# A change to a kernel

A Trainium2 kernel in raw Bass. Each change is traced through the code before it is run; then its result is given, and at the end why.

## The inputs

From the reference program:

~~~python
kernel_name = 'mk_hybrid_d1_jaxref_r8_8713a9'
~~~

The reference program's inputs, by name, type and shape:

~~~text
L0_attn_a_x: float32 [8, 256, 128]
L0_attn_a_Wq: float32 [128, 128]
L0_attn_a_bq: float32 [128]
L0_attn_a_Wk: float32 [128, 128]
L0_attn_a_bk: float32 [128]
L0_attn_a_Wv: float32 [128, 128]
L0_attn_a_bv: float32 [128]
L0_attn_a_Wo: float32 [128, 128]
L0_attn_a_bo: float32 [128]
L0_attn_b_W_K: float32 [16, 64, 128]
L0_attn_b_W_Q: float32 [16, 64, 128]
L0_attn_b_W_V: float32 [16, 64, 128]
L0_attn_b_W_O: float32 [128, 1024]
L0_ffn_centroids: float32 [8, 128]
L0_ffn_ln_g: float32 [8, 128]
L0_ffn_ln_b: float32 [8, 128]
L0_ffn_w1: float32 [8, 512, 128]
L0_ffn_b1: float32 [8, 512]
L0_ffn_w2: float32 [8, 128, 512]
L0_ffn_b2: float32 [8, 128]
~~~

## The kernel

This version passes the check below. Parts that the changes do not touch are left out, as marked.

~~~python
from contextlib import ExitStack
import concourse.bass as bass
from concourse import mybir
F32 = mybir.dt.float32
BF16 = mybir.dt.bfloat16
I32 = mybir.dt.int32
ALU = mybir.AluOpType
ACT = mybir.ActivationFunctionType
AX = mybir.AxisListType
P = 128
NB = 8
L = 256
T = L // P
NT = NB * T
# ... lines 15 to 19 left out
ISCALE_A = float(DHA) ** -0.5
NU = NT // 4
# ... lines 22 to 24 left out
CHUNK = 2 * NB * P
PRODS = 3
PAIRED = (((0, 0), (2, 0), (4, 0), (6, 0)), ((1, 0), (3, 0), (5, 0), (7, 0), (0, 1)))
ROUNDS = NB // 2
# ... lines 29 to 32 left out
NPAIR = HB // 2
STEPS = NPAIR // 2
# ... lines 35 to 38 left out
NE = 8
F = 512
FC = F // P
NTOK = NB * L
GT = 4
NG = NT // GT
PASS = ((0, 1, 2, 3), (0, 1, 2), (3,))
PTOK = tuple(len(g) * GT * P for g in PASS)
NSLOT = tuple((n + NE * (P - 1)) // P for n in PTOK)
NDYN = tuple(n - NE for n in NSLOT)
S0 = (0, NSLOT[0], NSLOT[0] + NSLOT[1], sum(NSLOT))
D0 = (0, NDYN[0], NDYN[0] + NDYN[1])
START = (0, 0, PTOK[1])
RUN = ((S0[0], S0[1]), (S0[1], S0[3]))
NDMAX = max(NDYN)
# ... lines 54 to 60 stand in the diff
C_SLOT = C_UPTO + NE * NE
C_NEXT = C_SLOT + NDMAX
C_FULL = C_NEXT + NDMAX
C_TOKEN = C_FULL + JMAX
C_PART = C_TOKEN + NT
C_REGION = C_PART + 1
C_COLS = C_REGION + 2 * GT * NE
def constants():
# ... lines 69 to 81 left out
    c[:, C_TOKEN:C_TOKEN + NT] = r[:, None] + P * (n // NB) + L * (n % NB)
    c[:, C_PART] = r
# ... lines 84 to 96 left out
def view(tile, offset, dims, rows=P):
    step = tile[:].ap[0][0]
    return bass.AP(tile, offset, [[step, rows]] + [list(d) for d in dims])
# ... lines 100 to 105 left out
    def after(self, ins):
        self.n += 1
        assert self.n <= self.per
        ins.then_inc(self.sem, 1)
        self.eng.wait_ge(self.sem, self.base + self.n)
# ... lines 111 to 113 left out
def hybrid_layer(nc, x_in, w_a, wo_a, b_a, bo_a, w_b, wo_b, cent, w1, w2, b2, sel_in, const, out):
    ctx = ExitStack()
    with ctx:
# ... lines 117 to 122 left out
        ps = ctx.enter_context(nc.psum_tensor("ps", [P, 8 * 512], F32))
        wide = ps
        bank = [ps[:, (5 + i) * 512:(6 + i) * 512] for i in range(3)]
        cst = sb("cst", [P, C_COLS])
        ident = cst[:, C_ID:C_ID + P]
# ... lines 128 to 140 left out
        vT = sb("vT", [P, NB * W_A])
        vsum = sb("vsum", [P, NB])
# ... lines 143 to 152 left out
        wring = [pv[:, i * WP:(i + 1) * WP] for i in range(WR)]
        w2s = sb("w2s", [P, NE * FC * D])
        b2s = sb("b2s", [P, NE * D])
        before = sb("before", [P, P], BF16)
# ... lines 157 to 164 left out
        both = sb("both", [P, NT])
# ... lines 166 to 185 left out
        past = sb("past", [P, NDMAX * NE])
        owner_f = sb("owner_f", [P, NDMAX])
        own_w2 = sb("own_w2", [P, NDMAX], I32)
        own_wp = sb("own_wp", [P, NDMAX], I32)
        step_r = sb("step_r", [P, NE])
        step_v = sb("step_v", [P, NE])
        past2 = sb("past2", [P, NDMAX * NE])
        first_f = sb("first_f", [P, NDMAX])
        first_r = sb("first_r", [P, NDMAX], I32)
        past3 = sb("past3", [P, NDMAX * NE])
        valid = sb("valid", [P, NDMAX])
        skip = sb("skip", [P, S0[3]])
        xs = [pv[:, WR * WP + i * ROW:WR * WP + (i + 1) * ROW] for i in range(XR)]
        xsT = [pv[:, XS_AT + i * P:XS_AT + (i + 1) * P] for i in range(2)]
        hT = [pv[:, WR * WP + XR * ROW + i * F:WR * WP + XR * ROW + (i + 1) * F] for i in range(2)]
        ys = [pv[:, XS_AT + (2 + i) * P:XS_AT + (3 + i) * P] for i in range(YR)]
        dest = [sb(f"dest{i}", [P, 1], I32) for i in range(YR)]
        xs_dram = nc.dram_tensor("sorted_in", (NE * NTOK, ROW), F32, kind="Internal").ap()
        x_dram = nc.dram_tensor("after_ffn", (NTOK, D), F32, kind="Internal").ap()
# ... lines 205 to 215 left out
        (a_ve, a_rs, a_xn, a_xT, a_xTs, a_proj, a_qkv, a_p, a_s, a_lm, a_e, a_w, a_ex, a_pv, a_sum, a_y,
         a_x, a_vs, a_df, a_z) = sems("a_", "ve rs xn xT xTs proj qkv p s lm e w ex pv sum y x vs df z")
        in_f, in_b, in_r, filled, in_back = sems("", "in_f in_b in_r filled in_back")
        (n_ve, n_rs) = sems("n_", "ve rs")
        (f_ve, f_rs, f_cf, f_vh, f_res, f_vT, f_vTs, f_aff, f_oh, f_am, f_ea, f_al, f_rank, f_row, f_hs, f_total,
         f_tab, f_sent, f_tx, f_xs, f_h, f_ha, f_hv, f_y, f_ys) = sems(
            "f_", "ve rs cf vh res vT vTs aff oh am ea al rank row hs total tab sent tx xs h ha hv y ys")
        f_ld, f_wl = [sem(f"f_ld{i}") for i in range(XR)], [sem(f"f_wl{i}") for i in range(WR)]
        f_st = [sem(f"f_st{i}") for i in range(YR)]
        (b_w, b_xn, b_xT, b_xTs, b_j, b_qk, b_vp, b_v, b_s, b_mx, b_e, b_r, b_n, b_t, b_pa, b_pd, b_pv,
         b_z, b_o, b_x) = sems("b_", "w xn xT xTs j qk vp v s mx e r n t pa pd pv z o x")
        own_ln, own_sm, own_sum, own_f = sems("own_", "ln sm sum f")
# ... lines 228 to 232 left out
        def slot(m):
            q = sum(m >= S0[i] for i in (1, 2))
            return q, m - S0[q]
# ... lines 236 to 244 left out
        def w1_of(m):
            s = slot(m)[1]
            return (wps, s * WP) if s < NE else (wring[dyn(m) % WR], 0)
        def depth(m):
            return 2 if slot(m)[0] == 0 else 1
        jb = wide[:, 4 * 512:5 * 512]
        wb_ = [wide[:, i * 512:(i + 1) * 512] for i in range(5)]
        aff_at = ((2 * 512, 6 * 512, 2 * 512, 6 * 512), 4 * (5 * 512,))
        rank_at = ((7 * 512, 3 * 512, 7 * 512, 3 * 512), 4 * (5 * 512,))
        total_at = (0, 5 * 512 + 64, 5 * 512 + 64)
        def turned_ps(m):
            return (bank[0], wb_[2])[m % 2] if m < S0[1] else wb_[1]
        def hid_act(m):
            return ((bank[1], wb_[3]) if m < S0[1] else (wb_[2], wb_[3]))[m % 2]
        def hid_dve(m):
            return ((bank[2], wb_[4]) if m < S0[1] else (wb_[4], bank[2]))[m % 2]
        def y_ps(m):
            return wb_[m % 2 if m < S0[1] else 0][:, 0:D]
        def at(b, j):
            return (b + j // STEPS, j % STEPS)
        def nth(n):
            return n[0] * STEPS + n[1]
        def ok(n):
            return not isinstance(n[0], int) or 0 <= n[0] < NB
        def all_steps(step, lead, tail):
            for i in range(-lead, NB * STEPS + tail):
                step(*at(0, i))
        def group_at(n):
            return divmod(nth(n) - 2 * STEPS - 1, 2 * STEPS)
        def place_of(k, p):
            return p if k == 0 else p % GT // 2 * NB + p // GT * 2 + p % 2
        def p_at(n, x, hh, t):
            return ((n[1] % 2 * 2 + x) * 2 + hh) * BLOCKS * P + t * P
        def m_at(n, x):
            return (n[1] % 2 * 2 + x) * 2 * T
        def some(b):
            return not isinstance(b, int) or 0 <= b < NB
        def least(b, n):
            return b if not isinstance(b, int) else min(b, n)
        def batch_at(place):
            return place % ROUNDS * 2 + place // ROUNDS
# ... lines 286 to 296 left out
        def _(sp):
# ... lines 298 to 302 left out
            sp.dma_start(cst[:], const).then_inc(in_c, 16)
# ... lines 304 to 319 left out
            def slots(q):
                def load(m):
                    s = m - S0[q]
                    need(sp, f_ys, max(m - XR + 1, 0))
                    src = xs_dram[s * NTOK + START[q]:s * NTOK + START[q] + P, :] if s < NE else \
                        xs_dram[bass.ds(at_r[s - NE], P), :]
                    sp.dma_start(xs[m % XR][:], src).then_inc(f_ld[m % XR], 16)
                def load_w(d):
                    before = [m for m in range(S0[3]) if slot(m)[1] >= NE and dyn(m) == D0[q] + d - WR]
                    need(sp, f_ha, before[0] + 1 if before else 0)
                    need(sp, f_hv, before[0] + 1 if before else 0)
                    place = (D0[q] + d) % WR
                    sp.dma_start(wring[place][:], w1[:, bass.ds(at_w[d], WP)]).then_inc(f_wl[place], 16)
                sp.wait_ge(f_sent, (NT if q == 0 else 2 * NT - GT if q == 1 else 2 * NT) * 16)
                for m in range(S0[q], S0[q] + NE):
                    load(m)
                sp.wait_ge(f_tab, q + 1)
                at_r = loaded(first_r, NDYN[q], mybir.EngineType.SP, NE * NTOK - P)
                at_w = loaded(own_wp, NDYN[q], mybir.EngineType.SP, (NE - 1) * WP)
                for d in range(min(WR, NDYN[q])):
                    load_w(d)
                for s in range(NE, NSLOT[q]):
                    load(S0[q] + s)
                    if s - NE >= WR:
                        load_w(s - NE)
            slots(0)
            wait_all(sp, f_st, S0[1])
            bv = x_dram.rearrange("(b t p) d -> t p b d", p=P, t=T)
            for i, (lo, hi) in enumerate(RELOAD):
                for t in range(T):
                    sp.dma_start(xr[:, t * NB + lo:t * NB + hi, :], bv[t][:, lo:hi, :]).then_inc(in_x[i], 16)
            slots(1)
            slots(2)
            wait_all(sp, f_st, S0[3])
        @block.gpsimd
        def _(pool):
            nc.gpsimd.memset(mhalf[:], -0.5)
            nc.gpsimd.memset(view(kT, 0, [[W_A, NB], [1, P]]), 0.0)
            nc.gpsimd.memset(view(vT, 0, [[W_A, NB], [1, P]]), 0.0)
# ... lines 359 to 361 left out
            for u in range(NU):
# ... lines 363 to 365 left out
            own = Own(pool, own_sum, 1)
            def add_up(r):
                own.turn(r)
# ... lines 369 to 371 left out
                own.after(nc.gpsimd.tensor_tensor(view(sum4, 0, [[4 * P, 2], [1, 4 * P]]),
# ... lines 373 to 385 left out
            def dispatch(k, g, tiles=range(GT)):
                n = k * NG + g + 1
                pool.wait_ge(f_row, n)
                pool.wait_ge(f_vh, n)
                pool.wait_ge(f_res, n)
                pool.wait_ge(f_al, n)
                for i in tiles:
# ... lines 393 to 396 left out
            def give_back(m, place):
                q = m % YR
                pool.wait_ge(f_ys, m + 1)
                nc.gpsimd.indirect_dma_start(
                    out=place, out_offset=bass.IndirectOffsetOnAxis(ap=dest[q][:, 0:1], axis=0),
# ... lines 402 to 409 left out
            def powers_b(q):
                lo, n = RELOAD[q][0], RELOAD[q][1] - RELOAD[q][0]
                pool.wait_ge(n_ve, q + 1)
                nc.gpsimd.tensor_tensor(view(rstd, lo, [[NB, T], [1, n]]), view(veps, lo, [[NB, T], [1, n]]),
                                        view(mhalf, 0, [[n, T], [1, n]]), ALU.pow).then_inc(n_rs, 1)
            def divide(b, j):
                n = (b, j)
                for x in range(2):
                    pool.wait_ge(b_r, 2 * nth(n) + x + 1)
                    for t in range(T):
                        px = view(pb, p_at(n, x, 0, t), [[BLOCKS * P, 2], [1, (t + 1) * P]])
                        last = nc.gpsimd.tensor_tensor(
                            px, px, view(prec, m_at(n, x) + t * 2, [[1, 2], [0, (t + 1) * P]]), ALU.mult)
# ... lines 423 to 435 left out
            wait_all(pool, f_ld, S0[1])
            powers_b(0)
            powers_b(1)
            all_steps(step, 0, 0)
            dispatch(1, NG - 2, range(1, GT))
# ... lines 441 to 447 stand in the diff
                    dispatch(1, NG - 1, [i])
        @block.scalar
        def _(act):
            def turned(u):
                act.wait_ge(a_xT, u + 1)
# ... lines 453 to 462 left out
            def sum_values():
                act.wait_ge(a_qkv, 3 * NU)
                for b in range(NB):
# ... lines 466 to 474 left out
            nc.scalar.copy(before[:], cst[:, C_BEFORE:C_BEFORE + P])
            nc.scalar.copy(region[:], cst[0:1, C_REGION:C_COLS]).then_inc(in_r, 1)
# ... lines 477 to 479 left out
            for u in range(NU):
                projected(u, 0)
                projected(u, 1)
                if u + 1 < NU:
                    turned(u + 1)
                projected(u, 2)
# ... lines 486 to 499 stand in the diff
                need(act, f_aff, n)
                nc.scalar.copy(vTt[:], bank[k][:]).then_inc(f_vTs, 1)
            def exps(k, g):
                act.wait_ge(f_am, k * NG + g + 1)
                nc.scalar.activation(ea[:, g * GT:(g + 1) * GT], arg[:, g * GT:(g + 1) * GT],
                                     ACT.Exp).then_inc(f_ea, 1)
            def normed(m):
                tile, c = w1_of(m)
                act.wait_ge(f_tx, m + 1)
                need(act, f_h, m - 1)
                if slot(m)[1] >= NE:
                    act.wait_ge(f_wl[dyn(m) % WR], landed(dyn(m), WR) + 16)
                nc.scalar.activation(xsT[m % 2][:], turned_ps(m)[:, 0:P], ACT.Identity,
                                     bias=tile[:, c + F + FC + 1:c + F + FC + 2],
                                     scale=tile[:, c + F + FC:c + F + FC + 1]).then_inc(f_xs, 1)
            def hidden(m):
# ... lines 516 to 518 left out
                for c in (0, 1):
                    last = nc.scalar.activation(hT[m % 2][:, c * P:(c + 1) * P], hid_act(m)[:, c * P:(c + 1) * P],
                                                ACT.Relu, bias=tile[:, b + F + c:b + F + c + 1])
                last.then_inc(f_ha, 1)
            def ffn(k):
                lo, hi = RUN[k]
                normed(lo)
                normed(lo + 1)
                for m in range(lo, hi):
# ... lines 528 to 538 stand in the diff
                    residual(0, g)
                    turned_v(0, g)
                if g > 0:
# ... lines 542 to 556 stand in the diff
                c = (2 * x + hh) * BLOCKS * P
                nc.scalar.copy(pT[:, c:c + BLOCKS * P], bank[hh][:, 0:BLOCKS * P]).then_inc(b_pa, 1)
            def copy_v(n, i):
                act.wait_ge(b_vp, nth(n) + 3)
                c = (i % 2 * HB + i // 2 * 8) * DHB
                nc.scalar.copy(vb[:, c:c + 8 * DHB], bank[2][:]).then_inc(b_v, 1)
            def step(b, j):
                n, n1 = (b, j), at(b, j + 1)
                bv = b + j // 2
                h, d = group_at(n)
                if ok(n):
                    copy_p(n, 0, 1)
                    copy_p(n, 0, 0)
# ... lines 570 to 581 stand in the diff
                    residual(1, h)
            act.wait_ge(f_sent, NT * 16)
            all_steps(step, 3, 0)
            ffn(1)
        @block.tensor
        def _(pe):
# ... lines 588 to 621 left out
            def expand(i):
# ... lines 623 to 630 left out
                for h in range(2):
                    rows = slice(64 * h, 64 * (h + 1))
# ... lines 633 to 636 left out
            def out_a(r):
# ... lines 638 to 640 left out
                if k % 2 == 0:
                    need(pe, a_x, r // 2 - 1)
                    nc.tensor.matmul(wide[:, o_bank(r):o_bank(r) + 512], view(cst, C_ID, [[0, P]], rows=1),
# ... lines 644 to 661 left out
            for u in range(NU):
                project(u)
                if u + 2 < NU:
# ... lines 665 to 673 left out
            pe.wait_ge(a_qkv, 3 * NU)
# ... lines 675 to 682 left out
            def turn_v(k, g):
                pe.wait_ge(f_vh, k * NG + g + 1)
                need(pe, f_vTs, k * NG + g)
                for i in range(GT):
                    t = g * GT + i
                    last = nc.tensor.transpose(bank[k][:, i * P:(i + 1) * P], pack[:, t * ROW:t * ROW + D], ident)
                last.then_inc(f_vT, 1)
            def affinity(k, g):
                pe.wait_ge(f_vTs, k * NG + g + 1)
                for i in range(GT):
                    c = aff_at[k][g] + i * NE
                    last = nc.tensor.matmul(wide[:, c:c + NE], vTt[:, i * P:(i + 1) * P], cent_s[:], start=True, stop=True)
                last.then_inc(f_aff, 1)
# ... lines 696 to 714 left out
            def totals(q):
                pe.wait_ge(f_hs, (NG, 2 * NG - 1, 2 * NG)[q])
                for h in PASS[q]:
                    last = nc.tensor.matmul(wide[:, total_at[q]:total_at[q] + NE], ones_bf[:],
# ... lines 719 to 721 left out
            def turn_x(m):
                pe.wait_ge(f_ld[m % XR], landed(m, XR) + 16)
                need(pe, f_xs, m + 1 - depth(m))
                nc.tensor.transpose(turned_ps(m)[:, 0:P], xs[m % XR][:, 0:D], ident).then_inc(f_tx, 1)
# ... lines 726 to 734 left out
            def output(m, at_e):
# ... lines 736 to 739 left out
                for c in range(FC):
                    w = w2s[:, s * F + c * D:s * F + (c + 1) * D] if s < NE else \
                        w2s[:, bass.ds(at_e[s - NE] + c * D, D)]
                    last = nc.tensor.matmul(y_ps(m), hT[m % 2][:, c * P:(c + 1) * P], w, start=c == 0, stop=c == FC - 1)
                last.then_inc(f_y, 1)
            def ffn(k):
                lo, hi = RUN[k]
                at_e = []
# ... lines 748 to 759 stand in the diff
                        turn_x(m + 2)
                    if m > lo:
                        q, s = slot(m - 1)
                        if s == NE - 2:
                            pe.wait_ge(f_tab, q + 1)
                            at_e = loaded(own_w2, NDYN[q], mybir.EngineType.PE, (NE - 1) * F)
                        output(m - 1, at_e)
                output(hi - 1, at_e)
            pe.wait_ge(a_x, NU)
            pe.wait_ge(in_r, 1)
            pe.wait_ge(in_f, 4 * 16)
# ... lines 771 to 779 stand in the diff
                pe.wait_ge(b_xn, b + 1)
                need(pe, b_pa, 3 * STEPS * b - 6)
                for t in range(T):
                    last = nc.tensor.transpose(bank[1][:, t * P:(t + 1) * P], xn[:, t * D:(t + 1) * D], ident)
                last.then_inc(b_xT, 1)
# ... lines 785 to 798 left out
            def out_proj_b(n):
                need(pe, b_z, nth(n))
                if ok(n):
# ... lines 802 to 807 left out
            def scores_b(n, x):
                pe.wait_ge(b_qk, 2 * nth(n) + x + 1)
                need(pe, b_e, 2 * nth(n) + x - 1)
                r = (n[1] % 2 * 2 + x) * 2 * L
                for t in range(T):
                    for hh in range(2):
                        rows = slice(hh * DHB, (hh + 1) * DHB)
                        c = (2 * x + hh) * 512 + t * P
# ... lines 816 to 820 left out
            def turn_p(n, x):
                pe.wait_ge(b_n, 2 * nth(n) + x + 1)
                for hh in (1, 0):
                    if x == 1:
                        pe.wait_ge(b_pa, 3 * nth(n) + 2 - hh)
                    elif hh == 1:
# ... lines 827 to 830 left out
                        if n[1] == 2:
                            need(pe, b_xTs, least(n[0] + 2, NB))
# ... lines 833 to 841 left out
                    for c in range(BLOCKS):
                        o = p_at(n, x, hh, c)
                        last = nc.tensor.transpose(bank[hh][:, c * P:(c + 1) * P], pb[:, o:o + P], ident)
                    last.then_inc(b_t, 1)
            def values_b(n):
                pe.wait_ge(b_pa, 3 * nth(n) + 3)
                pe.wait_ge(b_pd, nth(n) + 1)
                pe.wait_ge(b_v, least(nth(n) + 3, NB * STEPS))
                need(pe, b_z, nth(n))
                for x in range(2):
                    for kt in range(T):
                        for hh in range(2):
                            c = (2 * x + hh) * BLOCKS * P + kt * 2 * P
                            v = (kt * HB + 2 * (2 * n[1] + x) + hh) * DHB
                            last = nc.tensor.matmul(bank[2][hh * DHB:(hh + 1) * DHB, x * L + kt * P:(x + 1) * L],
# ... lines 857 to 859 left out
            def step(b, j):
                n, n1, n2 = (b, j), at(b, j + 1), at(b, j + 2)
                bv = b + j // 2
                if ok(n1):
                    scores_b(n1, 0)
                    scores_b(n1, 1)
                if ok(n):
                    turn_p(n, 0)
                if ok(n2):
                    project_qk(n2, 0)
                if some(bv) and j != 1 or some(b) and j == 1:
                    project_v(n, bv, (j + 2) % STEPS)
                if ok(n):
                    turn_p(n, 1)
                if ok(n2):
                    project_qk(n2, 1)
                h, d = group_at(n)
                if 0 <= h < NG - 1 and d == 3:
                    pe.wait_ge(b_pa, 3 * nth(n) + 3)
                    turn_v(1, h)
                if 0 <= h < NG - 1 and d == 4:
                    pe.wait_ge(b_pd, nth(n) + 1)
                    affinity(1, h)
# ... lines 883 to 887 left out
                if j == 1 and some(b + 1):
                    turn_xb(b + 1)
                if j == 0 and some(b - 1):
                    out_proj_b(n)
                if ok(n):
                    values_b(n)
            pe.wait_ge(f_ys, S0[1])
# ... lines 895 to 898 left out
        def _(dve):
            def xtile(b, t):
                return xres[:, bass.ds((t * NB + b) * D, D)]
            def statistics(tiles, cols, done):
                for t in tiles:
                    last = nc.vector.bn_stats(stat[:, t * 6:(t + 1) * 6], xres[:, t * D:(t + 1) * D])
                lno.after(last)
                for t in tiles:
                    last = nc.vector.bn_aggr(mv[:, t * 2:(t + 1) * 2], stat[:, t * 6:(t + 1) * 6])
                lno.after(last)
                lo = tiles[0]
# ... lines 910 to 913 left out
            def norm_a(u):
                dve.wait_ge(a_rs, u + 1)
                need(dve, a_xT, u - 1)
                for i in range(4):
                    n = 4 * u + i
                    c = u % 2 * UL + i * D
                    last = nc.vector.tensor_scalar(xn[:, c:c + D], xres[:, n * D:(n + 1) * D], mv[:, 2 * n:2 * n + 1],
                                                   rstd[:, n:n + 1], ALU.subtract, ALU.mult)
                last.then_inc(a_xn, 1)
            def products(t, c):
# ... lines 924 to 927 left out
                for g in range(2):
# ... lines 929 to 933 left out
                    nc.vector.tensor_tensor(view(prod, i % PRODS * CHUNK + g * 4 * 2 * P, dve_out),
                                            view(qT, u * UL, [[P, 4]] + pairs + [[1, P]]),
                                            view(kT, window(t, 4 * g, off), dve_k), ALU.mult).then_inc(a_p, 1)
# ... lines 937 to 953 left out
            def weights(t):
# ... lines 955 to 957 left out
                smo.after(nc.vector.scalar_tensor_tensor(zall[:], e0, float(L), wide[:, t * 512:t * 512 + P], ALU.mult,
# ... lines 959 to 961 left out
                nc.vector.tensor_tensor(w, w, view(zinv, 0, [[0, n + 1], [1, P]]), ALU.mult).then_inc(a_w, 1)
            def weigh_values(i):
# ... lines 964 to 968 left out
                for s in (4 * c, 4 * c + 2) if c < 2 else range(8, rest(t) + 1):
                    o, w = r % RP * 2 * SLOTS * P + s * P, e_bank(i) + (s - 4 * c) * P
                    if c < 2:
                        off = OFFS[t][s]
                        last = nc.vector.tensor_tensor(view(pv, o, [[SLOTS * P, 2], [P, 2], [1, P]]),
                                                       view(wide, w, [[512, 2], [P, 2], [1, P]]),
                                                       view(vT, window(t, 2 * k, off),
                                                            [[W_A, 2], [off - OFFS[t][s + 1], 2], [1, P]]), ALU.mult)
                    else:
                        v = view(vsum, 2 * k, [[1, 2], [0, P]]) if s == rest(t) else \
                            view(vT, window(t, 2 * k, OFFS[t][s]), [[W_A, 2], [1, P]])
                        last = nc.vector.tensor_tensor(view(pv, o, [[SLOTS * P, 2], [1, P]]),
                                                       view(wide, w, [[512, 2], [1, P]]), v, ALU.mult)
                last.then_inc(a_pv, 1)
            def residual_a(u):
                r = 2 * u + 1
                dve.wait_ge(a_y, r + 1)
                xu = xres[:, u * UL:(u + 1) * UL]
                nc.vector.tensor_tensor(xu, xu, wide[:, o_bank(r):o_bank(r) + UL], ALU.add).then_inc(a_x, 1)
# ... lines 988 to 991 left out
            for u in range(NU):
                if u + 1 < NU:
# ... lines 994 to 1006 left out
            dve.wait_ge(a_qkv, 3 * NU)
            dve.wait_ge(a_vs, 1)
            for r in range(NR):
                for c in range(3):
                    weigh_values(3 * r + c)
                if r == 1:
                    differences(1)
                if r == 2:
# ... lines 1015 to 1021 stand in the diff
                return tile[:, lo * NE:(lo + n) * NE].rearrange("p (t e) -> p t e", e=NE)
            def means(k, g):
                lo = g * GT
                for t in range(lo, lo + GT):
                    x = place_of(k, t) * D
                    last = nc.vector.bn_stats(stat[:, t * 6:(t + 1) * 6], xres[:, x:x + D])
                fo.after(last)
                for t in range(lo, lo + GT):
                    last = nc.vector.bn_aggr(fmv[:, t * 2:(t + 1) * 2], stat[:, t * 6:(t + 1) * 6])
                fo.after(last)
            def spread(g):
                lo = g * GT
                var = view(fmv, 2 * lo + 1, [[2, GT]])
                one, two = vv[:, 2 * lo:2 * lo + GT], vv[:, 2 * lo + GT:2 * lo + 2 * GT]
                fo.after(nc.vector.tensor_scalar(one, var, EPS, None, ALU.add))
# ... lines 1037 to 1043 stand in the diff
                dve.wait_ge(f_rs, k * NG + g + 1)
                nc.vector.tensor_tensor(both[:, own], r1, r2, ALU.mult)
                nc.vector.tensor_scalar(plus[:, own], r1, 1.0, None, ALU.add)
                fo.after(nc.vector.scalar_tensor_tensor(shift[:, own], view(fmv, 2 * lo, [[2, GT]]), -1.0, r1,
# ... lines 1048 to 1059 stand in the diff
                aff = view(wide, aff_at[k][g], [[NE, GT], [1, NE]])
                fo.after(nc.vector.tensor_reduce(amax[:, own], aff, AX.X, ALU.max))
                fo.after(nc.vector.tensor_tensor(experts_of(pick, lo, GT), aff, view(amax, lo, [[1, GT], [0, NE]]),
# ... lines 1063 to 1071 stand in the diff
                dve.wait_ge(f_oh, k * NG + g + 1)
                with nc.allow_low_precision(reason="counts of at most GT, exact in bfloat16"):
                    nc.vector.tensor_reduce(hsum[:, g * NE:(g + 1) * NE], view(onehot, lo * NE, [[1, NE], [NE, GT]]),
                                            AX.X, ALU.add).then_inc(f_hs, 1)
# ... lines 1076 to 1082 stand in the diff
                fo.after(nc.vector.tensor_tensor(experts_of(pick, lo, GT), view(wide, rank_at[k][g], [[NE, GT], [1, NE]]),
# ... lines 1084 to 1130 stand in the diff
                need(dve, f_st[q], landed(m, YR))
                t = xs[m % XR]
                b2e = b2s[:, s * D:(s + 1) * D] if s < NE else b2s[:, bass.ds(at_e[s - NE] // FC, D)]
                nc.vector.tensor_tensor(dest[q][:], t[:, 2 * D + 1:ROW], skip[:, m:m + 1], ALU.max)
                fo.after(nc.vector.scalar_tensor_tensor(t[:, D:2 * D], b2e, t[:, 2 * D:2 * D + 1], t[:, D:2 * D],
                                                        ALU.mult, ALU.add))
            def hidden(m):
# ... lines 1138 to 1140 left out
                for c in (2, 3):
                    last = nc.vector.tensor_scalar(hT[m % 2][:, c * P:(c + 1) * P],
                                                   hid_dve(m)[:, (c - 2) * P:(c - 1) * P],
                                                   tile[:, b + F + c:b + F + c + 1], 0.0, ALU.add, ALU.max)
                last.then_inc(f_hv, 1)
            def finish(m):
                dve.wait_ge(f_y, m + 1)
                t = xs[m % XR]
                nc.vector.scalar_tensor_tensor(ys[m % YR][:], y_ps(m), t[:, 2 * D:2 * D + 1], t[:, D:2 * D], ALU.mult,
                                               ALU.add).then_inc(f_ys, 1)
            def ffn(k):
                lo, hi = RUN[k]
                at_e = []
                for m in range(lo, hi):
                    q, s = slot(m)
                    if s == NE:
# ... lines 1157 to 1196 stand in the diff
            dve.wait_ge(in_b, 2 * 16)
            nc.vector.tensor_scalar(wb[:, 0:HB * DHB], wb[:, 0:HB * DHB], float(DHB) ** -0.5, None,
                                    ALU.mult).then_inc(b_w, 1)
            def statistics_b(q):
                lo, hi = RELOAD[q]
                dve.wait_ge(in_x[q], 48)
                statistics([t * NB + b for t in range(T) for b in range(lo, hi)], [[NB, T], [1, hi - lo]], n_ve)
            def norm_b(b):
                need(dve, b_xT, b)
                dve.wait_ge(n_rs, 1 if b == 0 else 2 if b < 4 else 3 if b < 6 else 4)
                for t in range(T):
                    last = nc.vector.tensor_scalar(xn[:, t * D:(t + 1) * D], xtile(b, t),
                                                   mv[:, bass.ds((t * NB + b) * 2, 1)],
                                                   rstd[:, bass.ds(t * NB + b, 1)], ALU.subtract, ALU.mult)
# ... lines 1211 to 1225 left out
            def scored(n):
                dve.wait_ge(b_s, nth(n) + 1)
            def max_b(n, x, hh, t):
                m, c, open_at = m_at(n, x) + t * 2 + hh, (2 * x + hh) * 512 + t * P, C_CAUSAL - t * P
                s = wide[:, c:c + (t + 1) * P]
                ins = nc.vector.tensor_tensor_reduce(out=s, in0=s, in1=cst[:, open_at:C_CAUSAL + P], scale=-1.0,
                                                     scalar=-MASKED * 2, op0=ALU.add, op1=ALU.min,
                                                     accum_out=nmax[:, m:m + 1])
                if hh and t:
                    ins.then_inc(b_mx, 1)
            def invert(n, x):
                dve.wait_ge(b_e, 2 * nth(n) + x + 1)
                m = m_at(n, x)
                nc.vector.reciprocal(prec[:, m:m + 2 * T], psum[:, m:m + 2 * T]).then_inc(b_r, 1)
            def residual_b(b):
                dve.wait_ge(b_o, b + 1)
                xb = bass.AP(xres, b * D, [[NT * D, P], [NB * D, T], [1, D]])
                nc.vector.tensor_tensor(xb, xb, view(wide, 5 * 512, [[D, T], [1, D]]), ALU.add).then_inc(b_x, 1)
            def step(b, j):
                n, n1, n2 = (b, j), at(b, j + 1), at(b, j + 2)
# ... lines 1246 to 1256 stand in the diff
                if ok(n2):
                    copy_qk(n2, 0)
                if ok(n1):
                    max_b(n1, 1, 0, 0)
                    max_b(n1, 1, 0, 1)
                    max_b(n1, 1, 1, 0)
                if ok(n):
                    copy_p(n)
                if ok(n1):
                    max_b(n1, 1, 1, 1)
                    invert(n1, 0)
                if j == 1 and some(b + 1):
# ... lines 1269 to 1274 stand in the diff
                    norm_b(b + 1)
                if n in ((-1, 2), (0, 0), (0, 1)):
                    statistics_b(nth(n) + 2 if b == 0 else 1)
                h, d = group_at(n)
                if 0 <= h < NG - 1:
                    if d == 0:
                        dve.wait_ge(b_x, 2 * h + 2)
                        means(1, h)
                    if d == 1:
                        spread(h)
                    if d == 2:
                        norm(1, h)
                    if d == 4:
                        choose(1, h)
                        count(1, h)
                    if d == 5:
                        if h == NG - 2:
                            take_totals(1)
                        place(1, h)
            statistics_b(0)
            norm_b(0)
            dve.wait_ge(f_sent, NT * 16)
            nc.vector.tensor_copy(view(pack, 2 * D + 1, [[GT * ROW, NG], [2 * ROW, T], [ROW, 2]]),
                                  view(cst, C_TOKEN, [[2, NG], [NB, T], [1, 2]]))
# ... lines 1299 to 1304 stand in the diff
    import concourse.bacc as bacc
    from concourse.bass_utils import run_bass_kernel_spmd as run
    a = {k.replace("L0_", ""): np.asarray(v) for k, v in inputs.items()}
    laid = {
        "x": a["attn_a_x"],
# ... lines 1310 to 1329 left out
    args.append(nc.dram_tensor("out_0", (NB, L, D), F32, kind="ExternalOutput").ap())
    hybrid_layer(nc, *args)
    return run(nc, [arrays], core_ids=[0]).results[0]["out_0"]
~~~

## The check

Each version is built for the chip and then run in the instruction-level simulator with its race detector on. The run must end, and the outputs must be finite and agree with the reference within bounds. A version can fail by a data race, a semaphore race, a deadlock, NaN or inf, wrong values, a read of memory that it has not written, or a refusal by the build. The simulator fills memory that was never written with NaN and refuses most reads of bytes that still belong to an earlier tile. The race detector takes semaphore waits and drains, with what follows from them, as order. Queue order serves between TensorE's matmuls and transposes, except in the row-tile case below; on another engine it does not order a compute instruction's write after an earlier compute instruction's read, whatever the distance. It also counts as data races, when nothing orders them, two engines on one PSUM bank and 32-partition quadrant, reads included; two matmuls from different row tiles of one tiling mode into one bank and quadrant; and two Pool instructions in which different Q7 cores both read or both write the same 16 partitions, the cores being counted from each operand's start partition. A wait on an engine's compute instruction covers its earlier compute instructions. Most reads of SBUF or PSUM bytes last written under another tensor's name are refused, padding included.

## Change 1, to the kernel above

~~~diff
--- before.py
+++ after.py
@@ -54,7 +54,7 @@
 JMAX = NTOK // P - 1
 ROW = 2 * D + 2
 WP = F + FC + 2
-XR, WR, YR = 8, 7, 4
+XR, WR, YR = 8, 6, 8
 XS_AT = WR * WP + XR * ROW + 2 * F
 SKIP = 4096.0
 C_ID, C_BEFORE, C_OPEN, C_CAUSAL, C_FIRST, C_UPTO = 0, 128, 256, 384, 512, 520
@@ -441,7 +441,7 @@
             powers(1, NG - 1)
             for m in range(*RUN[1]):
                 give_back(m, out.rearrange("b l d -> (b l) d"))
-                i = m - S0[1] - 9
+                i = m - S0[1] - 6
                 if 0 <= i < GT:
                     if i == 0:
                         pool.wait_ge(f_sent, (2 * NT - GT) * 16)
@@ -486,14 +486,16 @@
             sum_values()
             for t in range(T):
                 exps_a(t)
-            def residual(k, g):
+            def residual(k, g, tiles=range(GT)):
                 n = k * NG + g + 1
                 act.wait_ge(f_cf, n)
-                for t in range(g * GT, (g + 1) * GT):
+                for i in tiles:
+                    t = g * GT + i
                     x = place_of(k, t) * D
                     last = nc.scalar.activation(pack[:, t * ROW + D:t * ROW + 2 * D], xres[:, x:x + D],
                                                 ACT.Identity, bias=shift[:, t:t + 1], scale=plus[:, t:t + 1])
-                last.then_inc(f_res, 1)
+                if GT - 1 in tiles:
+                    last.then_inc(f_res, 1)
             def turned_v(k, g):
                 n = k * NG + g
                 act.wait_ge(f_vT, n + 1)
@@ -528,11 +530,13 @@
                     hidden(m)
                     if m + 2 < hi:
                         normed(m + 2)
+                    if k == 1 and m - lo == 3:
+                        turned_v(1, NG - 1)
                     if k == 1 and m - lo == 4:
-                        turned_v(1, NG - 1)
+                        residual(1, NG - 1, [0, 1])
+                    if k == 1 and m - lo == 5:
+                        residual(1, NG - 1, [2, 3])
                     if k == 1 and m - lo == 6:
-                        residual(1, NG - 1)
-                    if k == 1 and m - lo == 8:
                         exps(1, NG - 1)
             for g in range(NG + 1):
                 if g < NG:
@@ -542,15 +546,16 @@
                     exps(0, g - 1)
             act.wait_ge(in_f, 4 * 16)
             ffn(0)
-            def exp_b(n, x):
+            def exp_b(n, x, heads=(0, 1)):
                 act.wait_ge(b_mx, 2 * nth(n) + x + 1)
-                for hh in range(2):
+                for hh in heads:
                     for t in range(T):
                         o, m = p_at(n, x, hh, t), m_at(n, x) + t * 2 + hh
                         c = (2 * x + hh) * 512 + t * P
                         last = nc.scalar.activation(pb[:, o:o + (t + 1) * P], wide[:, c:c + (t + 1) * P], ACT.Exp,
                                                     bias=nmax[:, m:m + 1], scale=-1.0, accum_out=psum[:, m:m + 1])
-                last.then_inc(b_e, 1)
+                if 1 in heads:
+                    last.then_inc(b_e, 1)
             def copy_p(n, x, hh):
                 act.wait_ge(b_t, 4 * nth(n) + 2 * x + 2 - hh)
                 need(act, b_pv, nth(n))
@@ -570,12 +575,13 @@
                 if 0 <= h < NG - 1 and d == 5:
                     exps(1, h)
                 if ok(n1):
-                    exp_b(n1, 0)
+                    exp_b(n1, 0, [0])
+                if some(bv) and j != 1 or some(b) and j == 1:
+                    copy_v(n, (j + 2) % STEPS)
                 if ok(n):
                     copy_p(n, 1, 1)
-                if some(bv) and j != 1 or some(b) and j == 1:
-                    copy_v(n, (j + 2) % STEPS)
                 if ok(n1):
+                    exp_b(n1, 0, [1])
                     exp_b(n1, 1)
                 if 0 <= h < NG - 1 and d == 3:
                     turned_v(1, h)
@@ -748,12 +754,13 @@
                 turn_x(lo)
                 turn_x(lo + 1)
                 for m in range(lo, hi):
+                    if k == 1 and m - lo == 4:
+                        turn_v(1, NG - 1)
                     if k == 1 and m - lo == 5:
-                        turn_v(1, NG - 1)
+                        affinity(1, NG - 1)
                     if k == 1 and m - lo == 7:
-                        affinity(1, NG - 1)
-                    if k == 1 and m - lo == 10:
                         rank(1, NG - 1)
+                    if k == 1 and m - lo == 8:
                         totals(2)
                     hidden(m)
                     if m + 2 < hi:
@@ -771,9 +778,10 @@
             for g in range(NG + 1):
                 if g < NG:
                     turn_v(0, g)
-                    affinity(0, g)
                 if g > 0:
                     rank(0, g - 1)
+                if g < NG:
+                    affinity(0, g)
             totals(0)
             ffn(0)
             def turn_xb(b):
@@ -1015,7 +1023,6 @@
                     weights(1)
                 if r in (3, 5, 7):
                     residual_a((r - 3) // 2)
-            residual_a(NU - 1)
             fo = Own(dve, own_f, 1000)
             fo.turn(0)
             def experts_of(tile, lo, n):
@@ -1037,7 +1044,7 @@
                 fo.after(nc.vector.reciprocal(rv[:, lo:lo + GT], one))
                 fo.after(nc.vector.tensor_tensor(var2[:, lo:lo + GT], var, rv[:, lo:lo + GT], ALU.mult))
                 nc.vector.tensor_scalar(two, var2[:, lo:lo + GT], EPS, None, ALU.add).then_inc(f_ve, 1)
-            def norm(k, g):
+            def scales(k, g):
                 lo = g * GT
                 own = slice(lo, lo + GT)
                 r1, r2 = rr[:, 2 * lo:2 * lo + GT], rr[:, 2 * lo + GT:2 * lo + 2 * GT]
@@ -1048,12 +1055,19 @@
                                                         ALU.mult, ALU.mult))
                 nc.vector.tensor_tensor(root2[:, own], vv[:, 2 * lo + GT:2 * lo + 2 * GT], r2,
                                         ALU.mult).then_inc(f_cf, 1)
-                for t in range(lo, lo + GT):
+            def normed(k, g, tiles):
+                dve.wait_ge(f_cf, k * NG + g + 1)
+                for i in tiles:
+                    t = g * GT + i
                     x = place_of(k, t) * D
                     last = nc.vector.tensor_scalar(pack[:, t * ROW:t * ROW + D], xres[:, x:x + D],
                                                    fmv[:, 2 * t:2 * t + 1], both[:, t:t + 1], ALU.subtract, ALU.mult)
-                last.then_inc(f_vh, 1)
-            def choose(k, g):
+                if GT - 1 in tiles:
+                    last.then_inc(f_vh, 1)
+            def norm(k, g):
+                scales(k, g)
+                normed(k, g, range(GT))
+            def best(k, g):
                 lo = g * GT
                 own = slice(lo, lo + GT)
                 dve.wait_ge(f_aff, k * NG + g + 1)
@@ -1063,9 +1077,15 @@
                                                  ALU.is_equal))
                 fo.after(nc.vector.tensor_tensor(experts_of(pick2, lo, GT), experts_of(pick, lo, GT),
                                                  view(cst, C_FIRST, [[0, GT], [1, NE]]), ALU.mult))
+            def first_best(k, g):
+                lo = g * GT
+                own = slice(lo, lo + GT)
                 fo.after(nc.vector.tensor_reduce(pmax[:, own], experts_of(pick2, lo, GT), AX.X, ALU.max))
                 nc.vector.tensor_tensor(experts_of(onehot, lo, GT), experts_of(pick2, lo, GT),
                                         view(pmax, lo, [[1, GT], [0, NE]]), ALU.is_equal).then_inc(f_oh, 1)
+            def choose(k, g):
+                best(k, g)
+                first_best(k, g)
             def count(k, g):
                 lo = g * GT
                 own = slice(lo, lo + GT)
@@ -1076,7 +1096,7 @@
                 fo.after(nc.vector.scalar_tensor_tensor(arg[:, own], amax[:, own], -1.0, root2[:, own],
                                                         ALU.mult, ALU.mult))
                 nc.vector.tensor_scalar(arg[:, own], arg[:, own], 80.0, None, ALU.min).then_inc(f_am, 1)
-            def place(k, g):
+            def rows_of(k, g):
                 lo = g * GT
                 own = slice(lo, lo + GT)
                 dve.wait_ge(f_rank, k * NG + g + 1)
@@ -1084,47 +1104,71 @@
                                                  experts_of(onehot, lo, GT), ALU.mult))
                 fo.after(nc.vector.tensor_reduce(row_f[:, own], experts_of(pick, lo, GT), AX.X, ALU.add))
                 nc.vector.tensor_copy(row[:, own], row_f[:, own]).then_inc(f_row, 1)
+            def shares(k, g):
+                lo = g * GT
+                own = slice(lo, lo + GT)
                 dve.wait_ge(f_ea, k * NG + g + 1)
                 fo.after(nc.vector.tensor_scalar(pmax[:, own], ea[:, own], 1.0, None, ALU.add))
                 nc.vector.reciprocal(view(pack, lo * ROW + 2 * D, [[ROW, GT]]), pmax[:, own]).then_inc(f_al, 1)
+            def place(k, g):
+                rows_of(k, g)
+                shares(k, g)
             def take_totals(q):
                 dve.wait_ge(f_total, q + 1)
                 fo.after(nc.vector.tensor_copy(total_s[:], wide[:, total_at[q]:total_at[q] + NE]))
                 fo.after(nc.vector.tensor_scalar(skip[:, S0[q]:S0[q] + NE], total_s[:], cst[:, C_PART:C_PART + 1],
                                                  SKIP, ALU.is_le, ALU.mult))
-            def tables(q):
-                nd, jm = NDYN[q], PTOK[q] // P - 1
+            def extras(q):
+                jm = PTOK[q] // P - 1
                 ov = over[:, 0:NE * jm].rearrange("p (e j) -> p e j", j=jm)
                 fo.after(nc.vector.tensor_tensor(ov, view(total_s, 0, [[1, NE], [0, jm]]),
                                                  view(cst, C_FULL, [[0, NE], [1, jm]]), ALU.is_gt))
                 fo.after(nc.vector.tensor_reduce(extra[:], ov, AX.X, ALU.add))
+            def ends(q):
                 up = upto[:].rearrange("p (a b) -> p a b", b=NE)
                 fo.after(nc.vector.tensor_tensor(up, view(cst, C_UPTO, [[NE, NE], [1, NE]]),
                                                  view(extra, 0, [[0, NE], [1, NE]]), ALU.mult))
                 nc.vector.tensor_scalar(step_r[:], extra[:], -float(P), float(NTOK), ALU.mult, ALU.add)
                 fo.after(nc.vector.tensor_reduce(end[:], up, AX.X, ALU.add))
-                pa = past[:, 0:nd * NE].rearrange("p (s e) -> p s e", e=NE)
+            def of_slots(tile, q):
+                return tile[:, 0:NDYN[q] * NE].rearrange("p (s e) -> p s e", e=NE)
+            def owners(q):
+                nd = NDYN[q]
+                pa = of_slots(past, q)
                 fo.after(nc.vector.tensor_tensor(pa, view(end, 0, [[0, nd], [1, NE]]),
                                                  view(cst, C_SLOT, [[1, nd], [0, NE]]), ALU.is_le))
                 fo.after(nc.vector.tensor_reduce(owner_f[:, 0:nd], pa, AX.X, ALU.add))
                 nc.vector.tensor_scalar(own_wp[:, 0:nd], owner_f[:, 0:nd], float(NE - 1), float(WP), ALU.min, ALU.mult)
-                fo.after(nc.vector.tensor_scalar(own_w2[:, 0:nd], owner_f[:, 0:nd], float(NE - 1), float(F), ALU.min, ALU.mult))
-                pa2 = past2[:, 0:nd * NE].rearrange("p (s e) -> p s e", e=NE)
-                fo.after(nc.vector.tensor_tensor(pa2, pa, view(step_r, 0, [[0, nd], [1, NE]]), ALU.mult))
+                fo.after(nc.vector.tensor_scalar(own_w2[:, 0:nd], owner_f[:, 0:nd], float(NE - 1), float(F), ALU.min,
+                                                 ALU.mult))
+            def firsts(q):
+                nd = NDYN[q]
+                pa2 = of_slots(past2, q)
+                fo.after(nc.vector.tensor_tensor(pa2, of_slots(past, q), view(step_r, 0, [[0, nd], [1, NE]]), ALU.mult))
                 fo.after(nc.vector.tensor_reduce(first_f[:, 0:nd], pa2, AX.X, ALU.add))
                 fo.after(nc.vector.tensor_tensor(first_f[:, 0:nd], first_f[:, 0:nd], cst[:, C_NEXT:C_NEXT + nd], ALU.add))
                 nc.vector.tensor_scalar(first_r[:, 0:nd], first_f[:, 0:nd], float((NE - 1) * NTOK + PTOK[q] - P),
                                         float(START[q]), ALU.min, ALU.add).then_inc(f_tab, 1)
+            def steps_v(q):
                 nc.vector.tensor_tensor(step_v[:, 0:NE - 1], total_s[:, 1:NE], total_s[:, 0:NE - 1], ALU.subtract)
                 fo.after(nc.vector.memset(step_v[:, NE - 1:NE], -4.0 * NTOK))
                 fo.after(nc.vector.scalar_tensor_tensor(step_v[:], extra[:], float(P), step_v[:], ALU.mult, ALU.add))
-                pa3 = past3[:, 0:nd * NE].rearrange("p (s e) -> p s e", e=NE)
-                fo.after(nc.vector.tensor_tensor(pa3, pa, view(step_v, 0, [[0, nd], [1, NE]]), ALU.mult))
+            def valids(q):
+                nd = NDYN[q]
+                pa3 = of_slots(past3, q)
+                fo.after(nc.vector.tensor_tensor(pa3, of_slots(past, q), view(step_v, 0, [[0, nd], [1, NE]]), ALU.mult))
                 fo.after(nc.vector.tensor_reduce(valid[:, 0:nd], pa3, AX.X, ALU.add))
                 fo.after(nc.vector.scalar_tensor_tensor(valid[:, 0:nd], valid[:, 0:nd], total_s[:, 0:1],
                                                         cst[:, C_NEXT:C_NEXT + nd], ALU.add, ALU.subtract))
-                fo.after(nc.vector.tensor_scalar(skip[:, S0[q] + NE:S0[q + 1]], valid[:, 0:nd], cst[:, C_PART:C_PART + 1], SKIP, ALU.is_le,
-                                                 ALU.mult))
+                fo.after(nc.vector.tensor_scalar(skip[:, S0[q] + NE:S0[q + 1]], valid[:, 0:nd],
+                                                 cst[:, C_PART:C_PART + 1], SKIP, ALU.is_le, ALU.mult))
+            def tables(q):
+                extras(q)
+                ends(q)
+                owners(q)
+                firsts(q)
+                steps_v(q)
+                valids(q)
             def before_y(m, at_e):
                 q, s = m % YR, slot(m)[1]
                 dve.wait_ge(f_ld[m % XR], landed(m, XR) + 16)
@@ -1157,40 +1201,67 @@
                         at_e = loaded(own_w2, NDYN[q], mybir.EngineType.DVE, (NE - 1) * F)
                     before_y(m, at_e)
                     hidden(m)
+                    i = m - lo if k == 1 else -1
+                    if i == 5:
+                        best(1, NG - 1)
+                    if i == 6:
+                        count(1, NG - 1)
+                    if i == 7:
+                        rows_of(1, NG - 1)
                     if m > lo:
                         finish(m - 1)
-                    if k == 1 and m - lo == 0:
-                        spread(NG - 1)
-                    if k == 1 and m - lo == 1:
-                        tables(1)
-                    if k == 1 and m - lo == 2:
-                        norm(1, NG - 1)
-                    if k == 1 and m - lo == 7:
-                        choose(1, NG - 1)
-                    if k == 1 and m - lo == 8:
-                        count(1, NG - 1)
-                    if k == 1 and m - lo == 10:
-                        place(1, NG - 1)
+                    if i == 0:
+                        scales(1, NG - 1)
+                    if i == 1:
+                        normed(1, NG - 1, [0, 1])
+                    if i == 2:
+                        normed(1, NG - 1, [2, 3])
+                    if i == 5:
+                        first_best(1, NG - 1)
+                    if i == 7:
+                        shares(1, NG - 1)
+                    if i == 9:
                         take_totals(2)
-                    if k == 1 and m - lo == 13:
-                        tables(2)
+                    if i == 10:
+                        extras(2)
+                    if i == 11:
+                        ends(2)
+                    if i == 12:
+                        owners(2)
+                    if i == 13:
+                        firsts(2)
+                    if i == 14:
+                        steps_v(2)
+                    if i == 15:
+                        valids(2)
                 finish(hi - 1)
-            dve.wait_ge(a_x, NU)
             nc.vector.tensor_copy(view(pack, 2 * D + 1, [[ROW, NT]]), cst[:, C_TOKEN:C_TOKEN + NT])
+            dve.wait_ge(a_x, NU - 1)
             for g in range(2):
                 means(0, g)
                 spread(g)
-            for g in range(NG + 2):
-                if g < NG:
-                    norm(0, g)
-                if g + 2 < NG:
-                    means(0, g + 2)
-                    spread(g + 2)
-                if 0 <= g - 1 < NG:
-                    choose(0, g - 1)
-                    count(0, g - 1)
-                if 0 <= g - 2:
-                    place(0, g - 2)
+            residual_a(NU - 1)
+            norm(0, 0)
+            means(0, 2)
+            spread(2)
+            norm(0, 1)
+            choose(0, 0)
+            count(0, 0)
+            dve.wait_ge(a_x, NU)
+            means(0, 3)
+            spread(3)
+            place(0, 0)
+            norm(0, 2)
+            choose(0, 1)
+            count(0, 1)
+            place(0, 1)
+            norm(0, 3)
+            choose(0, 2)
+            count(0, 2)
+            place(0, 2)
+            choose(0, 3)
+            count(0, 3)
+            place(0, 3)
             take_totals(0)
             tables(0)
             ffn(0)
@@ -1246,11 +1317,10 @@
                 bv = b + j // 2
                 if ok(at(b, j - 1)):
                     copy_z(at(b, j - 1))
-                if ok(n1):
-                    scored(n1)
                 if ok(n):
                     invert(n, 1)
                 if ok(n1):
+                    scored(n1)
                     for hh in range(2):
                         for t in range(T):
                             max_b(n1, 0, hh, t)
@@ -1269,6 +1339,8 @@
                     copy_xT(b + 1)
                 if ok(n2):
                     copy_qk(n2, 1)
+                if n == (NB, 0):
+                    tables(1)
                 if j == 0 and some(b - 1):
                     residual_b(b - 1)
                 if j == 0 and some(b) and some(b + 1):
@@ -1299,6 +1371,7 @@
             all_steps(step, 3, 1)
             dve.wait_ge(b_x, NB)
             means(1, NG - 1)
+            spread(NG - 1)
             ffn(1)
 def kernel(**inputs):
     import numpy as np
~~~

### Trace

1. Hunks, in order.
 - Constants: `XR, WR, YR = 8, 6, 8`. Moves `xs`, `hT`, `XS_AT`, `xsT` and `ys`, and changes the number of `wring`, `ys`, `dest`, `f_wl`, `f_st`.
 - Pool: the last dispatch goes from offset 9 to offset 6 of run 1.
 - ACT: `residual` takes tiles. In run 1 `turned_v` is at 3, `residual` at 4 and 5, `exps` at 6. `exp_b` is split by head and `copy_v` moves up.
 - PE: in run 1 `turn_v` is at 4, `affinity` 5, `rank` 7, `totals(2)` 8 (before: 5, 7, 10, 10). In pass 0 `rank(0, g-1)` goes before `affinity(0, g)`.
 - DVE helpers: `norm`, `choose`, `place` and `tables` are split.
 - DVE run 1: `best` 5, `count` 6 and `rows_of` 7 come before `finish(m - 1)`; the rest come after it, with `take_totals(2)` at 9 and the table parts at 10 to 15.
 - DVE pass 0: unrolled, with `residual_a(NU - 1)` moved in.
 - DVE attention B: `scored` later, `tables(1)` at (NB, 0), `spread(NG - 1)` before `ffn(1)`.

2. Sizes. NT = 16, NG = 4. PTOK = 2048, 1536, 512; NSLOT = 23, 19, 11; NDYN = 15, 11, 3; S0 = 0, 23, 42, 53. Run 1 is m = 23..52, offsets 0..29. The view of `pv` loses one WP = 518 columns and gains four P = 512 columns for `ys`, so it ends 6 columns earlier. `dest` gains four [P, 1] tiles. No overlap: `ys` starts at `XS_AT + 2 * P`, after both `xsT`.

3. Do the rings still wait for their users? `load_w` finds the slot with `dyn(m) == D0[q] + d - WR` and waits `f_ha` and `f_hv` for it, so WR = 6 is followed. `before_y` waits `f_st[q]` with `landed(m, YR)`, and `give_back` uses `m % YR`. SP order: the load for offset i+2 needs `f_ys` for offset i-6, and the weight load ahead of it needs `hidden` of offset i-5. Both are behind the PE's own position, so no cycle arises here.

4. Pass 0 residuals. DVE increments `a_x` in `residual_a`; u = 0, 1, 2 precede the wait `a_x >= NU - 1` = 3. `means(0, 0..2)` read tiles 0..11, the units u = 0..2. `means(0, 3)` reads u = 3 after `dve.wait_ge(a_x, NU)`. PE reaches `turn_v(0, 0)` only past `pe.wait_ge(a_x, NU)`, and `residual_a(NU - 1)` stands before `choose(0, 0)`. This closes.

5. Does the pass 0 swap deadlock? `rank(0, 0)` follows `turn_v(0, 1)`, which needs `f_vh` = 2 from `norm(0, 1)`. DVE issues that before `choose(0, 0)` and `place(0, 0)`. `place(0, 1)` needs `rank(0, 1)`, after `turn_v(0, 2)`, and `norm(0, 2)` is already issued. `place(0, 2)` follows `norm(0, 3)`. ACT's `exps(0, g-1)` needs only `f_am`, issued earlier by `count`. No cycle.

6. Attention B. `exp_b(n1, 0, [0])` waits for the same `b_mx`, and `b_e` rises only when head 1 is done. `copy_v` before `copy_p(n, 1, 1)`: PE issues `project_v` before `turn_p(n, 1)`, so `b_vp` arrives without the later copy. `tables(1)` at (8, 0) follows `take_totals(1)`, met where nth - 9 = 21, i.e. nth = 30. It closes.

7. Banks in run 1. `turned_ps` is bank 1, `hid_act` banks 2 and 3, `hid_dve` banks 4 and 7, `y_ps` bank 0, `turn_v(1, ...)` bank 6. `aff_at[1]` and `rank_at[1]` are both 5*512, and `total_at[2]` is 5*512 + 64. Affinity, rank and totals therefore share bank 5, each on all 128 partitions. The DVE reads of that bank are `best` (offset 5), `rows_of` (offset 7) and `take_totals(2)` (offset 9).

8. Is `totals(2)` ordered after the read in `rows_of`? The read is `view(wide, rank_at[k][g], [[NE, GT], [1, NE]])`, after `dve.wait_ge(f_rank, 8)`, and its end is signalled on DVE's own semaphore and then `f_row`. PE's `totals` waits `f_hs` at `2 * NG` = 8, which `count` raises at DVE offset 6, one iteration before `rows_of`. That wait does not cover the read.

9. Could another PE wait cover it? From `rank` on, PE issues `hidden(7)`, `turn_x(9)`, the `f_tab` wait (raised by `tables(1)`, before run 1) with the load of `own_w2`, `output(6)`, then `totals(2)` (offsets from 23).
 - `turn_x(9)` needs `f_xs` through ACT's `normed(8)`, issued at ACT offset 6, and a load that needs `f_ys` only through `finish(1)`.
 - `hidden(7)` and `output(6)` have waits in left-out lines. DVE's `hidden(7)` consumes PE's `hidden(7)` and stands before `rows_of`. The only data `output(6)` needs from DVE are `hidden(6)` and, for the single bank 0, `finish(5)`, both at DVE offset 6.
 - `finish(6)` comes after `rows_of` but waits for `output(6)` itself, so PE cannot have waited for it.
 - The first PE instruction needing DVE's `hidden(7)` is `output(7)`, after `totals(2)`, and even that signal precedes `rows_of`.

10. Could the order run the other way, totals finished before the read? `rows_of` waits for `f_rank` (PE offset 7) and follows DVE's `hidden(7)`, fed by PE offset 7. Both precede `totals(2)`. The nearest wait on a later PE instruction is `finish(6)`, placed after `rows_of`, and `output(6)` also precedes `totals(2)`. Nothing orders the pair either way.

11. How did the old placement close this? PE issued `rank` and `totals(2)` together at offset 10, then `output(9)`. DVE ran `finish(9)`, waiting `f_y` of `output(9)`, before `place`. A wait on that later matmul covered `totals(2)`, so the read came after it. The change moves `rows_of` ahead of `finish` and `totals` to the next iteration, removing that cover.

12. Different columns (0..31 against 64..71) do not help: the Trainium skill's PSUM page says that two engines on one bank and quadrant collide even at disjoint columns, and that the guard must be by bank and quadrant.

13. Remaining places. `best` reads bank 5 before `f_oh`, two PE iterations ahead of `rank`; the wait lines of `rank` are left out. `owners(2)` at 12 rewrites `own_w2` after PE loaded it at offset 7 and DVE at 8. Pool's dispatch at offset 6 waits for `f_al` from DVE offset 7; DVE there needs no store of offset 0 or later, since YR = 8. No deadlock shows.

14. Forecast: the first fault is the unordered pair in bank 5, PE's `totals(2)` matmuls against DVE's rank read in `rows_of(1, NG - 1)`. It needs no unlucky timing for a detector that goes by waits. Earlier hunks close on the printed waits. The remaining doubt is the left-out lines of `totals` after its matmul, which could hardly hold a wait on `f_row`.

Verdict before the run: it fails with a data race (chance of passing: 10 in 100).

### Result

The version failed with a data race.

~~~text
PsumBankConflict: PSUM bank conflict (core 0): DVE READ(ps) and the earlier PE WRITE(ps) both use PSUM bank 5, partitions 0-31, and nothing orders them: the earlier instruction is PE instruction #1823 and engine DVE is only synchronized with PE instructions through #1817.
Prior Instruction I-5717 :  PE Matmult wait:S[f_hs]>=8 out=[dt.float32@ps_set+2624:[[4096, 128], [1, 8]]] in=[dt.bfloat16@hsum_set+24:[[32, 128], [1, 8]], dt.bfloat16@ones_bf_set:[[128, 128], [1, 128]]] start_tensor_calc=True stop_tensor_calc=True tile_size=(128, 128) tile_position=(0, 0)  update:S[f_total]++1
Current Instruction I-8374 : DVE TensorTensor wait:S[f_rank]>=8 out=[dt.float32@pick_set+96:[[128, 128], [1, 32]]] in=[dt.float32@ps_set+2560:[[4096, 128], [1, 32]], dt.bfloat16@onehot_set+96:[[128, 128], [1, 32]]] op=AluOpType.mult  update:S[own_f]++1
~~~

## Trying a fix

Steps 8 to 10 found it: PE #1823, at `ps` 2624 behind `f_hs` >= 8, is the `totals(2)` matmul; the DVE read at 2560 behind `f_rank` >= 8 is `rows_of(1, NG - 1)`, synchronized only through #1817. PE must wait for that read; `f_row` signals it.

~~~diff
--- before.py
+++ after.py
@@ -762,4 +762,5 @@
                         rank(1, NG - 1)
                     if k == 1 and m - lo == 8:
+                        pe.wait_ge(f_row, 2 * NG)
                         totals(2)
                     hidden(m)
~~~

The eighth `f_row` increment follows the own-semaphore waits behind the bank 5 read, so `totals(2)` now comes after it. No cycle: `rows_of` stands ahead of `finish(6)` and needs only PE work up to `hidden(7)`, issued before the new wait. No later `f_row` increment exists. The remaining risk is a second fault beyond DVE offset 7, such as `owners(2)` rewriting tables, though the load waits appear to cover that. Chance of passing: 86 in 100.

The patched version passed the check.

The run confirms that the conflict is gone and that the added wait causes no deadlock; the patched version was not run on a chip. The patch cures the fault by real order: the last `f_row` increment follows the rank read. It gives up any overlap of `totals(2)`, and of the PE work queued behind it, with the rest of `rows_of`. No part of the change is undone, and no hunk was tested alone.

## Why change 1 failed

One engine per PSUM bank and quadrant at a time is the deciding rule, from the Trainium skill's PSUM page and the check. Before the change, a DVE wait on a matmul issued after the totals protected the read; afterwards neither engine waited past the other's access. By that page a real overlap raises `PSUM_COLLISION` and mostly gives the reader wrong data, disjoint columns included; a chip is at risk whenever the two meet (not run).

The trace in hindsight. The forecast of the trace was right. Steps 8 to 10 decided it and hold, and step 11 names correctly what `finish(9)` covered before. Step 11 is incomplete in what it says removed the cover: in the old version DVE's `hidden(10)`, fed by PE's `hidden(10)` behind `totals(2)`, also stood before `place`. Moving `rows_of` ahead of `finish` would by itself have left that cover. The deciding move is that of `totals(2)` to the iteration after `rank` and `rows_of`, since even `finish(6)` waits only for `output(6)`, which is ahead of it. The wait inside DVE's `hidden`, on which this and the try's word on a cycle rest, stands in left-out lines. Step 9 rested partly on the left-out waits of `hidden` and `output`, and step 6 on a `STEPS` of 4 whose definition chain is partly left out. The result settles the doubt of step 14: nothing in the left-out lines of `totals` ordered the pair. Step 13 named no second fault, and the patched version keeps those placements and passes.

To carry over. When a PSUM read is moved ahead of another wait on the matmul engine, or a matmul is moved to a later iteration, list every matmul into the same bank and 32-partition quadrants and check that each is still ordered with the read, even where the columns are disjoint. The same holds for any two of the engines that use PSUM.
